# A change to a kernel

A Trainium2 kernel in raw Bass. Each change is traced through the code before it is run; then its result is given, and at the end why.

## The inputs

From the reference program:

~~~python
kernel_name = 'mk_gnn_preln_d1_gnn_r32_9343e1'
~~~

The reference program's inputs, by name, type and shape:

~~~text
x: float32 [3125, 128]
src: int32 [53125]
dst: int32 [53125]
L0_gnn_enc_W: float32 [3, 128, 128]
L0_gnn_enc_b: float32 [3, 128]
L0_gnn_conv_W: float32 [9, 128, 128]
L0_gnn_conv_att_src: float32 [9, 128]
L0_gnn_conv_att_dst: float32 [9, 128]
L0_gnn_conv_b: float32 [9, 128]
L0_gnn_dec_W: float32 [3, 128, 128]
L0_gnn_dec_b: float32 [3, 128]
~~~

## The kernel

This version passes the check below. Parts that the changes do not touch are left out, as marked.

~~~python
import concourse.bass as bass
from concourse import mybir
from collections import namedtuple
from contextlib import ExitStack
F32 = mybir.dt.float32
I32 = mybir.dt.int32
U32 = mybir.dt.uint32
I16 = mybir.dt.int16
BF16 = mybir.dt.bfloat16
ALU = mybir.AluOpType
ACT = mybir.ActivationFunctionType
AX = mybir.AxisListType.X
NODES, FEAT, EDGES, LAYERS = 3125, 128, 53125, 9
SLOPE, LN_EPS, SOFTMAX_EPS = 0.2, 1e-5, 1e-16
LANES = 125
TILES = NODES // LANES
CHUNKS = 5
PER = TILES // CHUNKS
WIDE = PER * LANES
GRAIN = 25
ROWS = EDGES // GRAIN
ROWS_PER_LANE = ROWS // LANES
EDGES_PER_LANE = EDGES // LANES
BLOCK = 20
BLOCKS = -(-NODES // BLOCK)
TURN = 4
LAST_BASE = NODES - BLOCK
LAST_NEW = NODES - BLOCK * (BLOCKS - 1)
HALF = 80
WINDOW = 512
FETCHED = WINDOW - BLOCK
PASSES = WINDOW // 128
CODES = BLOCK * TILES
SHIFT = 12
NOWHERE = (1 << SHIFT) - 1
RING = 4
LEAD = 3
SLOTS = TILES * CHUNKS
TINY = 2.0 ** -64
HUGE = 2.0 ** 64
def gat_program(nc, x, src, dst, enc_W, enc_b, conv_W, att_src, att_dst, conv_b, dec_W, dec_b, out):
    packed_d = nc.dram_tensor("packed_d", [EDGES + FETCHED], I32, kind="Internal").ap()
    firsts_d = nc.dram_tensor("firsts_d", [ROWS], F32, kind="Internal").ap()
    windows_d = nc.dram_tensor("windows_d", [ROWS, FETCHED], I32, kind="Internal").ap()
    counts_d = nc.dram_tensor("counts_d", [LANES, TILES, BLOCKS * BLOCK], F32, kind="Internal").ap()
    overlapping = bass.AP(tensor=packed_d.tensor, offset=0, ap=[[GRAIN, ROWS], [1, FETCHED]])
    top = ExitStack()
    with top:
        def sb(name, shape, dt=F32, stack=top):
            return stack.enter_context(nc.sbuf_tensor(name, shape, dt))
        def sem(name):
            return top.enter_context(nc.semaphore(name))
# ... lines 53 to 56 left out
        psum = top.enter_context(nc.psum_tensor("psum", [128, 8, 512], F32))
# ... lines 58 to 67 left out
def taken(engine, whole, whole_ready, when):
    engine.wait_ge(whole_ready, 1)
    return engine.If(engine.value_load(whole[0:1, 0:1], min_val=0, max_val=1) == when)
def build_counts(nc, src, dst, conv_W, att_src, att_dst, packed_d, firsts_d, windows_d,
                 overlapping, counts, ident, att_cols, whole, whole_ready, psum, sem):
    scope = ExitStack()
    with scope:
        def sb(name, shape, dt=F32, stack=scope):
            return stack.enter_context(nc.sbuf_tensor(name, shape, dt))
# ... lines 77 to 127 left out
        def _(sp):
# ... lines 129 to 140 left out
            sp.wait_ge(firsts_in, 16)
            sp.dma_start(all_firsts[:, :], firsts_d.rearrange("(a j) -> a j", a=1).broadcast_to([HALF, ROWS])).then_inc(firsts_in, 16)
            sp.wait_ge(packed_out, 32)
            sp.dma_start(windows_d[:, :], overlapping).then_inc(windows_out, 16)
        @block.gpsimd
        def _(pool):
            nc.gpsimd.iota(base_i[:, :], [[BLOCK * HALF, 2]], base=0, channel_multiplier=BLOCK).then_inc(pool_setup, 1)
            nc.gpsimd.memset(beyond, NOWHERE << SHIFT).then_inc(pool_setup, 1)
            nc.gpsimd.iota(iota_i[:, :], [[1, CODES]], base=0, channel_multiplier=0,
                           allow_small_or_imprecise_dtypes=True).then_inc(pool_setup, 1)
            nc.gpsimd.iota(lane_numbers[:, :, :], [[1, LANES], [0, PASSES]], base=0, channel_multiplier=0,
                           allow_small_or_imprecise_dtypes=True).then_inc(pool_setup, 1)
            nc.gpsimd.memset(ident[:, :], 0.0).then_inc(pool_setup, 1)
            pool.wait_ge(pool_setup, 5)
# ... lines 155 to 169 left out
        def _(dve):
            done = [0]
            def link(ins):
                done[0] += 1
                ins.then_inc(step, 1)
                dve.wait_ge(step, done[0])
            dve.wait_ge(edges_in, 32)
            nc.vector.tensor_copy(firsts[:, :], edges[:, 1, :].rearrange("p (r g) -> p r g", g=GRAIN)[:, :, 0]).then_inc(firsts_ready, 1)
# ... lines 178 to 188 left out
            nc.vector.tensor_scalar(first_row[:, :], rows_below[:, :], -1.0, 0.0, ALU.add, ALU.max).then_inc(first_row_ready, 1)
            dve.wait_ge(step, done[0])
            nc.vector.memset(product[:, :], 0.0).then_inc(att_step, 1)
            dve.wait_ge(att_step, 1)
# ... lines 193 to 230 left out
            def one_hots(b, odd):
                if not isinstance(b, int) or b > 1:
                    dve.wait_ge(hot_used, PASSES * b - PASSES)
                at = slice(b, b + 1) if isinstance(b, int) else bass.ds(b, 1)
                nc.vector.tensor_tensor(lane_hot[:, odd, :, :], lane_numbers[:, :, :], lane_t[:, at, :].broadcast_to([128, LANES, PASSES]),
                                        ALU.is_equal).then_inc(hot_ready, 1)
                for j in range(PASSES):
                    nc.vector.tensor_scalar(code_hot[:, odd, j, :], iota_i[:, :], code_t[:, j, at], None, ALU.is_equal).then_inc(hot_ready, 1)
            for b in range(TURN):
                one_hots(b, b % 2)
# ... lines 241 to 246 left out
        def _(pe):
            pe.wait_ge(pool_setup, 6)
            for n, part in enumerate((lane_f, code_f)):
                pe.wait_ge(split_ready, n + 1)
                for j in range(PASSES):
                    for k in range(2):
                        at = WINDOW * k + 128 * j
                        last = nc.tensor.transpose(psum[:, 2 * n + j // 2, 256 * (j % 2) + HALF * k:256 * (j % 2) + HALF * (k + 1)],
                                                   part[:, at:at + 128], ident[0:HALF, 0:HALF])
                last.then_inc(turned, 1)
            pe.wait_ge(held_ready, 1)
            nc.tensor.matmul(psum[0:1, 6, 0:2], ones[:, :], held[:, :], start=True, stop=True).then_inc(held_summed, 1)
            def count(b, odd):
                for j in range(PASSES):
                    pe.wait_ge(hot_ready, (PASSES + 1) * b + j + 2)
                    last = nc.tensor.matmul(psum[0:LANES, 4 + odd, 0:CODES], lane_hot[:, odd, :, j], code_hot[:, odd, j, :],
                                            start=j == 0, stop=j == PASSES - 1)
                    last.then_inc(hot_used, 1)
            count(0, 0)
            count(1, 1)
# ... lines 267 to 273 left out
        def _(act):
            for n, part in enumerate((lane_t, code_t)):
                act.wait_ge(turned, n + 1)
                columns_first = part[:, :, :].rearrange("p c j -> p j c") if part is lane_t else part[:, :, :]
                nc.scalar.activation(columns_first.rearrange("p (a b) c -> p a b c", a=2),
                                     psum[:, 2 * n:2 * n + 2, :].rearrange("p a (b c) -> p a b c", b=2)[:, :, :, 0:2 * HALF],
                                     ACT.Copy).then_inc(turned_copied, 1)
            def store(bank, at, first_dst, dsts, number):
                act.wait_ge(hot_used, number * PASSES)
                nc.scalar.activation(counts[:, :, at].rearrange("p t i -> p i t"),
                                     psum[0:LANES, bank, first_dst * TILES:(first_dst + dsts) * TILES].rearrange("p (i t) -> p i t", t=TILES),
                                     ACT.Copy, scale=2.0, bias=-1.0).then_inc(block_stored, 1)
# ... lines 286 to 289 left out
def build_counts_of_any(nc, src, dst, counts_d, whole, whole_ready, psum, sem):
    scope = ExitStack()
    with scope:
        def sb(name, shape, dt=F32):
            return scope.enter_context(nc.sbuf_tensor("any_" + name, shape, dt))
        COLUMNS = EDGES_PER_LANE + TILES
# ... lines 296 to 316 left out
        def _(sp):
            with taken(sp, whole, whole_ready, 0):
                sp.dma_start(dst_i[:, 0:EDGES_PER_LANE], dst.rearrange("(p j) -> p j", p=LANES)).then_inc(edges_in, 16)
                sp.dma_start(src_i[:, 0:EDGES_PER_LANE], src.rearrange("(p j) -> p j", p=LANES)).then_inc(edges_in, 16)
                with sp.Fori(0, BLOCKS) as b:
                    sp.wait_ge(block_copied, b + 1)
                    sp.dma_start(counts_d[:, :, bass.ds(BLOCK * b, BLOCK)], block_counts[:, :, :]).then_inc(block_stored, 16)
                sp.wait_ge(block_stored, 16 * BLOCKS)
        @block.gpsimd
        def _(pool):
            with taken(pool, whole, whole_ready, 0):
                for ends in (src_i, dst_i):
                    nc.gpsimd.iota(ends[:, EDGES_PER_LANE:COLUMNS], [[LANES, TILES]], base=0, channel_multiplier=1).then_inc(loops_set, 1)
                nc.gpsimd.iota(iota_i[:, :], [[1, CODES]], base=0, channel_multiplier=0,
                               allow_small_or_imprecise_dtypes=True).then_inc(loops_set, 1)
        @block.vector
        def _(dve):
            with taken(dve, whole, whole_ready, 0):
                done = [0]
                def link(ins):
                    done[0] += 1
                    ins.then_inc(step, 1)
                    dve.wait_ge(step, done[0])
                dve.wait_ge(edges_in, 32)
                dve.wait_ge(loops_set, 3)
# ... lines 342 to 350 left out
                def one_hots(j):
                    at = slice(j, j + 1) if isinstance(j, int) else bass.ds(j, 1)
                    nc.vector.tensor_scalar(lane_hot[:, :], iota_i[:, 0:LANES], lane_f[:, at], None, ALU.is_equal).then_inc(hot_ready, 1)
                    nc.vector.tensor_scalar(code_hot[:, :], iota_i[:, :], code_f[:, at], None, ALU.is_equal).then_inc(hot_ready, 1)
                def one_block(b):
                    if not isinstance(b, int):
                        dve.wait_ge(hot_used, COLUMNS * b)
                        nc.vector.tensor_scalar(code_f[:, :], code_f[:, :], float(CODES), None, ALU.subtract).then_inc(step, 1)
                        dve.wait_ge(step, b + done[0])
                    one_hots(0)
                    with dve.Fori(1, COLUMNS) as j:
                        dve.wait_ge(hot_used, COLUMNS * b + j)
                        one_hots(j)
                one_block(0)
# ... lines 365 to 367 left out
        def _(pe):
            def add_column(b, j):
                pe.wait_ge(hot_ready, 2 * (COLUMNS * b + j) + 2)
                fixed = isinstance(j, int)
                nc.tensor.matmul(psum[0:LANES, 4, 0:CODES], lane_hot[:, :], code_hot[:, :], start=fixed and j == 0,
                                 stop=fixed and j > 0, skip_group_check=True).then_inc(hot_used, 1)
            def one_block(b):
                if not isinstance(b, int):
                    pe.wait_ge(block_copied, b)
                add_column(b, 0)
                with pe.Fori(1, COLUMNS - 1) as j:
                    add_column(b, j)
                add_column(b, COLUMNS - 1)
# ... lines 381 to 385 left out
        def _(act):
            def one_block(b):
                act.wait_ge(hot_used, COLUMNS * b + COLUMNS)
                if not isinstance(b, int):
                    act.wait_ge(block_stored, 16 * b)
                nc.scalar.activation(block_counts[:, :, :].rearrange("p t i -> p i t"),
                                     psum[0:LANES, 4, 0:CODES].rearrange("p (i t) -> p i t", t=TILES),
                                     ACT.Copy, scale=2.0, bias=-1.0).then_inc(block_copied, 1)
            with taken(act, whole, whole_ready, 0):
                one_block(0)
                with act.Fori(1, BLOCKS) as b:
                    one_block(b)
def network(nc, x, enc_W, enc_b, conv_W, conv_b, dec_W, dec_b, out, counts, counts_d, ident, att_cols,
            whole, whole_ready, psum, sem):
    scope = ExitStack()
    with scope:
        streamed = counts is None
        when = 0 if streamed else 1
        def sb(name, shape, dt=F32):
            return scope.enter_context(nc.sbuf_tensor("any_" + name if streamed else name, shape, dt))
# ... lines 406 to 415 left out
        feat_major = sb("feat_major", [128, WIDE])
# ... lines 417 to 432 left out
        dec_w = spare[:, 0:3 * FEAT].rearrange("p (k n) -> p k n", k=3)
        x_chunk = spare[0:LANES, 384:384 + PER * FEAT]
        result = spare[0:LANES, 1024:1024 + PER * FEAT]
        dec_row = spare[0:1, 1664:1664 + FEAT]
        one_row = spare[0:1, 1800:1800 + LANES]
        if streamed:
            max_tile = sb("max_tile", [LANES, WIDE])
# ... lines 440 to 444 left out
        weights_in = sem("layer_weights_in")
        dec_in = sem("dec_in")
        x_again = sem("x_again")
        stored = sem("stored")
        ones_set = sem("ones_set")
        ln_step = sem("ln_step")
        variance_ready = sem("variance_ready")
        root_ready = sem("root_ready")
        nodes_ready = sem("nodes_ready")
        nodes_turned = sem("nodes_turned")
        feats_ready = sem("feats_ready")
        dense_ready = sem("dense_ready")
        dense_copied = sem("dense_copied")
        hidden_mm = sem("hidden_mm")
        hidden_ready = sem("hidden_ready")
        al_ready = sem("al_ready")
        al_scaled = sem("al_scaled")
        maxed = [sem("maxed_even"), sem("maxed_odd")]
        largest_turned = sem("largest_turned")
        col_step = sem("col_step")
        col_done = sem("col_done")
        cols_ready = sem("cols_ready")
        rows_spread = sem("rows_spread")
        rows_ready = sem("rows_ready")
        distance_ready = sem("distance_ready")
        exponent_ready = sem("exponent_ready")
        clamped = sem("clamped")
        exp_ready = sem("exp_ready")
        weight_ready = sem("weight_ready")
        tile_used = sem("tile_used")
        denom_step = sem("denom_step")
        denom_ready = sem("denom_ready")
        sigmoid_ready = sem("sigmoid_ready")
        result_ready = sem("result_ready")
        block = scope.enter_context(nc.Block())
        SUMS, FINISH, START = 0, 4, 5
        PER_BANK = 512 // LANES
        def piece(bank, i, n=LANES):
            return psum[0:n, bank + i // PER_BANK, LANES * (i % PER_BANK):LANES * (i % PER_BANK) + LANES]
        def sums(even_odd, i, a=0, b=FEAT + 1):
            at = (FEAT + 1) * (i % 3)
            return psum[0:LANES, SUMS + 2 * even_odd + i // 3, at + a:at + b]
        def fresh(second, i, a, b):
            n = 3 - i
            return psum[0:LANES, FINISH + 2 * second + i, 0:n * (FEAT + 2)].rearrange("p (t f) -> p t f", f=FEAT + 2)[:, :, a:b]
        HELD_BACK = PER
        EARLY = TILES - HELD_BACK
        def maxima(ahead, c, first=0, end=TILES):
            return [(ahead, c, t) for t in range(first, end)]
        def in_slots(last_layer):
            own = maxima(0, 1, EARLY) + maxima(0, 2) + maxima(0, 3) + maxima(0, 4)
            done = TILES * (CHUNKS - 1) - 10
            slots = [[] for _ in range(SLOTS)]
            for k, m in enumerate(own):
                slots[k * done // len(own)].append(m)
            if not last_layer:
                for k, m in enumerate(maxima(1, 0, 0, EARLY)):
                    slots[done + k * (SLOTS - 1 - done) // EARLY].append(m)
            return slots
        AT_END = [maxima(1, 1, 0, 2), maxima(1, 1, 2, 11), maxima(1, 0, EARLY), maxima(1, 1, 11, 14), maxima(1, 1, 14, EARLY)]
        BEFORE_LAYERS = [m for c in range(CHUNKS) for to in (0, 1) for m in maxima(0, to, PER * c, PER * c + PER) if (to, c) != (1, CHUNKS - 1)]
        DENOMINATORS, ADD_X = 0, 15
        NEXT_PE, NEXT_ACT = (6, 9), (1, 2, 3, 4, 5, 7, 8, 10, 11, 13)
        DECODER_PE, DECODER_ACT = (4, 7, 10, 13), (1, 1, 2, 2, 3, 5, 5, 8, 8, 11, 11, 14, 14)
        TURN_MAX, COLUMNS, SPREAD, ROWS = 15, 16, 18, TILES - 1 - LEAD
        ENCODER = sorted(((c, stage) for c in range(CHUNKS) for stage in range(5)), key=lambda cs: (2 * cs[0] + cs[1], cs[0]))
        def dense_number(c, stage):
            return [cs for cs in ENCODER if 1 <= cs[1] <= 3].index((c, stage))
        def maxed_at(l, m):
            ahead, c, t = m
            k = following(l) if ahead else l
            return maxed[parity(k, c)], TILES * alike_before(k, c) + t + 1
        node_rows = lambda c: slice(c * WIDE, (c + 1) * WIDE)
        @block.sync
        def _(sp):
            with taken(sp, whole, whole_ready, when):
                for c in range(CHUNKS):
                    sp.dma_start(x_all[:, PER * c:PER * (c + 1), :],
                                 x[node_rows(c), :].rearrange("(t p) f -> p t f", p=LANES)).then_inc(x_in[c], 16)
                sp.dma_start(enc_w, enc_W.rearrange("k i n -> i k n")).then_inc(consts_in, 16)
                sp.dma_start(enc_bias[:, :], enc_b.rearrange("k f -> f k"), allow_slow_non_contiguous=True).then_inc(consts_in, 16)
                sp.dma_start(dec_bias[:, :], dec_b.rearrange("k f -> f k"), allow_slow_non_contiguous=True).then_inc(consts_in, 16)
                sp.dma_start(conv_bias[:, :], conv_b.rearrange("k f -> f k"), allow_slow_non_contiguous=True).then_inc(consts_in, 16)
                def load_tile(tile, loaded, used, count, c, t):
                    sp.wait_ge(used, count)
                    sp.dma_start(tile[:, :], counts_d[:, t, chunk_columns(c)]).then_inc(loaded, 16)
                def load_maxima(l, these, before):
                    for m in these:
                        used, count = maxed_at(l, before) if before else (ones_set, 1)
                        load_tile(max_tile, max_tile_in, used, count, m[1], m[2])
                        before = m
                    return before
                def stream_layer(l):
                    last_layer = isinstance(l.number, int)
                    before = (0, 1, EARLY - 1)
                    for slot, these in enumerate(in_slots(last_layer)):
                        before = load_maxima(l, these, before)
                        load_tile(weigh_tile, weigh_tile_in, tile_used, TILES + SLOTS * l.number + slot, *divmod(slot, TILES))
                        if last_layer and slot % TILES == TILES - 1:
                            c = slot // TILES
                            if c:
                                store_result(c - 1)
                            load_x(c)
                    if not last_layer:
                        load_maxima(l, sum(AT_END, []), before)
                def load_weights(k):
                    at = slice(k, k + 1) if isinstance(k, int) else bass.ds(k, 1)
                    sp.dma_start(weights[:, 0:FEAT], conv_W[at, :, :].rearrange("l k n -> (l k) n")).then_inc(weights_in, 16)
                    sp.dma_start(weights[:, FEAT:FEAT + 2], att_cols[:, at, :].rearrange("p l a -> p (l a)")).then_inc(weights_in, 16)
                def load_x(c):
                    sp.dma_start(x_chunk.rearrange("p (t f) -> p t f", f=FEAT),
                                 x[node_rows(c), :].rearrange("(t p) f -> p t f", p=LANES)).then_inc(x_again, 16)
                def store_result(c):
                    sp.wait_ge(result_ready, c + 1)
                    sp.dma_start(out[node_rows(c), :].rearrange("(t p) f -> p t f", p=LANES),
                                 result.rearrange("p (t f) -> p t f", f=FEAT)).then_inc(stored, 16)
                load_weights(0)
                if streamed:
                    load_maxima(FIRST, BEFORE_LAYERS, None)
                with sp.Fori(0, LAYERS // 2) as pair:
                    for second in range(2):
                        l = Layer(2 * pair + second, second, pair)
                        sp.wait_ge(hidden_mm, CHUNKS * l.number + CHUNKS)
                        load_weights(l.number + 1)
                        if streamed:
                            stream_layer(l)
                sp.wait_ge(tile_used, SLOTS * (LAYERS - 1) + TILES)
                sp.wait_ge(hidden_ready, CHUNKS * LAYERS)
                sp.dma_start(dec_w, dec_W.rearrange("k i n -> i k n")).then_inc(dec_in, 16)
                sp.dma_start(dec_row, dec_b[2:3, :]).then_inc(dec_in, 16)
                if streamed:
                    stream_layer(LAST)
# ... lines 577 to 584 left out
        def _(pool):
            with taken(pool, whole, whole_ready, when):
                nc.gpsimd.memset(hidden[:, 0, :, FEAT:FEAT + 1], 1.0).then_inc(ones_set, 1)
                nc.gpsimd.memset(hidden[:, 1, :, FEAT:FEAT + 1], 1.0).then_inc(ones_set, 1)
                pool.wait_ge(tile_used, SLOTS * (LAYERS - 1) + TILES)
                nc.gpsimd.memset(one_row, 1.0).then_inc(ones_set, 1)
        @block.vector
        def _(dve):
            with taken(dve, whole, whole_ready, when):
                ln = [0]
                def link(ins):
                    ln[0] += 1
                    ins.then_inc(ln_step, 1)
                    dve.wait_ge(ln_step, ln[0])
# ... lines 599 to 613 left out
                def normalise(c):
                    if c > 1:
                        dve.wait_ge(nodes_turned, c - 1)
                    for i in range(PER):
                        t = PER * c + i
                        last = nc.vector.tensor_scalar(nodes[c % 2][:, i, :], x_all[:, t, :], moments[:, t, 0:1],
                                                       spread[:, 1, t:t + 1], ALU.subtract, ALU.mult)
                    last.then_inc(nodes_ready, 1)
                maxima_taken = [0]
                def take_max(l, m, layers_before=None):
# ... lines 624 to 628 left out
                    if t % PER == 0:
                        dve.wait_ge(al_scaled, CHUNKS * k.number + t // PER + 1)
                    if streamed:
                        number = maxima_taken[0] if first_of_all else len(BEFORE_LAYERS) + SLOTS * l.number + maxima_taken[0]
                        dve.wait_ge(max_tile_in, 16 * number + 16)
                    maxima_taken[0] += 1
                    code = max_tile[:, :] if streamed else counts[:, t, chunk_columns(c)]
# ... lines 636 to 639 left out
                    else:
                        dve.wait_ge(done, count - 1)
                        ins = nc.vector.scalar_tensor_tensor(out=own, in0=code, scalar=al_s, in1=own, op0=ALU.min, op1=ALU.max)
                    ins.then_inc(done, 1)
                def columns(l, c):
                    g = step_number(l, c)
# ... lines 646 to 664 left out
                def exponent(l, c, t):
                    g = step_number(l, c)
                    if t == 0:
                        dve.wait_ge(rows_ready, g + 1)
                    dve.wait_ge(distance_ready, TILES * g + t + 1)
                    slot = ring[0:LANES, (TILES * c + t) % RING, :]
                    nc.vector.scalar_tensor_tensor(out=slot, in0=bent_row[:, parity(l, c), :], scalar=al_fifth[:, l.second, t:t + 1],
                                                   in1=slot, op0=ALU.subtract, op1=ALU.min).then_inc(exponent_ready, 1)
                def weigh(l, c, t):
                    g = step_number(l, c)
                    dve.wait_ge(exp_ready, TILES * g + t + 1)
                    slot = ring[0:LANES, (TILES * c + t) % RING, :]
                    if streamed:
                        dve.wait_ge(weigh_tile_in, 16 * (TILES * g + t) + 16)
                    code = weigh_tile[:, :] if streamed else counts[:, t, chunk_columns(c)]
                    nc.vector.scalar_tensor_tensor(out=slot, in0=code, scalar=1.0, in1=slot,
                                                   op0=ALU.add, op1=ALU.mult).then_inc(weight_ready, 1)
                def denominators(l, c):
                    g = step_number(l, c)
                    dve.wait_ge(tile_used, TILES * g + 2 * TILES)
                    dve.wait_ge(nodes_ready, g + CHUNKS)
                    for b, n in ((0, 3), (1, 2)):
                        last = nc.vector.tensor_scalar(
                            denom[:, 3 * b:3 * b + n],
                            psum[0:LANES, SUMS + 2 * parity(l, c) + b, 0:n * (FEAT + 1)].rearrange("p (i f) -> p i f", f=FEAT + 1)[:, :, FEAT],
                            2 * SOFTMAX_EPS, None, ALU.add)
                    last.then_inc(denom_step, 1)
                    dve.wait_ge(denom_step, g + 1)
                    nc.vector.reciprocal(denom[:, :], denom[:, :]).then_inc(denom_ready, 1)
                def add_x(c):
                    dve.wait_ge(sigmoid_ready, c + 1)
                    dve.wait_ge(x_again, 16 * c + 16)
                    nc.vector.tensor_tensor(result, result, x_chunk, ALU.add).then_inc(result_ready, 1)
                def layer(l):
                    last_layer = isinstance(l.number, int)
                    maxima_taken[0] = 0
                    exponent(l, 0, 0)
                    exponent(l, 0, 1)
                    for slot, these in enumerate(in_slots(last_layer)):
                        c, t = divmod(slot, TILES)
                        for m in these:
                            take_max(l, m, True)
                        weigh(l, c, t)
                        if slot + 2 < SLOTS:
                            exponent(l, *divmod(slot + 2, TILES))
                        if c and t == DENOMINATORS:
                            denominators(l, c - 1)
                        if c < CHUNKS - 1 and t == COLUMNS:
                            columns(l, c + 1)
                        if last_layer and c and t == ADD_X:
                            add_x(c - 1)
                    if last_layer:
                        denominators(l, CHUNKS - 1)
                        add_x(CHUNKS - 1)
                        return
                    for n, these in enumerate(AT_END):
                        for m in these:
                            take_max(l, m, True)
                        if n == 0:
                            denominators(l, CHUNKS - 1)
                        if n == 3:
                            columns(following(l), 0)
                normalise(0)
                normalise(1)
                for c in range(CHUNKS):
                    if c + 2 < CHUNKS:
                        normalise(c + 2)
                    for m in BEFORE_LAYERS:
                        if m[2] // PER == c:
                            take_max(FIRST, m)
                columns(FIRST, 0)
                with dve.Fori(0, LAYERS // 2) as pair:
                    for second in range(2):
                        layer(Layer(2 * pair + second, second, pair))
                layer(LAST)
        @block.tensor
        def _(pe):
            with taken(pe, whole, whole_ready, when):
                def turn_nodes(f, rows_read=None, second=0):
                    pe.wait_ge(nodes_ready, f + 1)
                    if rows_read is not None:
                        pe.wait_ge(rows_ready, rows_read)
                    for i in range(PER):
                        last = nc.tensor.transpose(piece(FINISH + 2 * second, i, 128), nodes[second][:, i, :], ident[0:LANES, 0:LANES])
                    last.then_inc(nodes_turned, 1)
                def dense(w, copied, second=0):
                    copied()
                    bank, x_t = FINISH + 2 * second, feats[second]
                    nc.tensor.matmul(psum[:, bank, 0:4 * LANES], w, x_t[:, 0:4 * LANES], start=True, stop=True)
                    nc.tensor.matmul(psum[:, bank + 1, 0:LANES], w, x_t[:, 4 * LANES:WIDE], start=True, stop=True).then_inc(dense_ready, 1)
                def make_hidden(f, k, first, frees_ring=False, second=0):
                    if first:
                        pe.wait_ge(weights_in, 32 * k + 32)
                    for i in range(PER):
                        at = (FEAT + 2) * (i % 3)
                        last = nc.tensor.matmul(psum[0:LANES, FINISH + 2 * second + i // 3, at:at + FEAT + 2],
                                                feats[second][:, LANES * i:LANES * (i + 1)],
                                                weights[:, :], start=True, stop=True)
                        if i == 0 and frees_ring:
                            last.then_inc(tile_used, TILES // CHUNKS)
                    last.then_inc(hidden_mm, 1)
                pe.wait_ge(consts_in, 64)
                for c, stage in ENCODER:
                    if stage == 0:
                        if c > 1:
                            pe.wait_ge(hidden_ready, c - 1)
                        turn_nodes(c, second=c % 2)
                    elif stage == 1:
                        dense(enc_w[:, 0, :], lambda: pe.wait_ge(feats_ready, c + 1), c % 2)
                    elif stage < 4:
                        dense(enc_w[:, stage - 1, :], lambda: pe.wait_ge(dense_copied, dense_number(c, stage - 1) + 1), c % 2)
                    else:
                        pe.wait_ge(dense_copied, dense_number(c, 3) + 1)
                        make_hidden(c, 0, c == 0, frees_ring=True, second=c % 2)
                def turn_largest(l, c):
                    g = step_number(l, c)
                    pe.wait_ge(*maxed_at(l, (0, c, TILES - 1)))
                    if not (isinstance(g, int) and g == 0):
                        pe.wait_ge(rows_ready, g)
                    if isinstance(l.number, int) and l.number == LAYERS - 1:
                        if c > 1:
                            pe.wait_ge(sigmoid_ready, c - 1)
                        pe.wait_ge(hidden_ready, CHUNKS * LAYERS)
                    else:
                        pe.wait_ge(hidden_ready, CHUNKS * (l.number + 1) + max(c - 1, 0))
                    for i in range(PER):
                        last = nc.tensor.transpose(piece(START, i), largest[:, parity(l, c), LANES * i:LANES * (i + 1)], ident[0:LANES, 0:LANES])
                    last.then_inc(largest_turned, 1)
                def spread_rows(l, c):
                    g = step_number(l, c)
                    pe.wait_ge(cols_ready, g + 1)
                    for q in range(2 * PER):
                        last = nc.tensor.transpose(piece(START, q), row_cols[:, q // PER, q % PER:q % PER + 1].broadcast_to([LANES, LANES]),
                                                   ident[0:LANES, 0:LANES])
                        if q % PER_BANK == PER_BANK - 1 or q == 2 * PER - 1:
                            last.then_inc(rows_spread, 1)
                def add_tile(l, c, t):
                    g = step_number(l, c)
                    pe.wait_ge(weight_ready, TILES * g + t + 1)
                    if t == 0:
                        pe.wait_ge(nodes_ready, g + CHUNKS - 1)
                    for i in range(PER):
                        last = nc.tensor.matmul(sums(parity(l, c), i), ring[0:LANES, (TILES * c + t) % RING, LANES * i:LANES * (i + 1)],
                                                hidden[0:LANES, l.second, t, :], start=t == 0 and i % 3 == 0, stop=t == TILES - 1,
                                                skip_group_check=True)
                    last.then_inc(tile_used, 1)
                def rows_used(l, c):
                    return step_number(l, min(c + 1, CHUNKS - 1)) + 1
                def finish_next(l, c):
                    f = step_number(following(l), c)
                    yield lambda: turn_nodes(f, rows_used(l, c))
                    def hid():
                        pe.wait_ge(feats_ready, f + 1)
                        make_hidden(f, l.number + 1, c == 0)
                    yield hid
                def finish_decoder(c):
                    f = LAYERS * CHUNKS + c
                    yield lambda: turn_nodes(f, rows_used(LAST, c))
                    def first():
                        pe.wait_ge(dec_in, 32)
                        dense(dec_w[:, 0, :], lambda: pe.wait_ge(feats_ready, f + 1))
                    yield first
                    yield lambda: dense(dec_w[:, 1, :], lambda: pe.wait_ge(dense_copied, 3 * CHUNKS + 2 * c + 1))
                    def logits():
                        pe.wait_ge(dense_copied, 3 * CHUNKS + 2 * c + 2)
                        pe.wait_ge(ones_set, 3)
                        for i in range(PER):
                            at = psum[0:LANES, FINISH + i // 4, FEAT * (i % 4):FEAT * (i % 4 + 1)]
                            nc.tensor.matmul(at, feat_major[:, LANES * i:LANES * (i + 1)], dec_w[:, 2, :], start=i % 4 == 0, stop=False,
                                             skip_group_check=True)
                            last = nc.tensor.matmul(at, one_row, dec_row, start=False, stop=True, skip_group_check=True)
                        last.then_inc(hidden_mm, 1)
                    yield logits
                def layer(l):
                    last_layer = isinstance(l.number, int)
                    finish = lambda c: list(finish_decoder(c) if last_layer else finish_next(l, c))
                    for slot in range(SLOTS):
                        c, t = divmod(slot, TILES)
                        if t == 0:
                            parts = finish(c - 1) if c else []
                        if parts and t in (DECODER_PE if last_layer else NEXT_PE):
                            parts.pop(0)()
                        if c < CHUNKS - 1 and t == TURN_MAX:
                            turn_largest(l, c + 1)
                        if c < CHUNKS - 1 and t == SPREAD:
                            spread_rows(l, c + 1)
                        add_tile(l, c, t)
                    for part in finish(CHUNKS - 1):
                        part()
                    if not last_layer:
                        turn_largest(following(l), 0)
                        spread_rows(following(l), 0)
                pe.wait_ge(ones_set, 2)
                turn_largest(FIRST, 0)
                spread_rows(FIRST, 0)
                with pe.Fori(0, LAYERS // 2) as pair:
                    for second in range(2):
                        layer(Layer(2 * pair + second, second, pair))
                layer(LAST)
        @block.scalar
        def _(act):
            with taken(act, whole, whole_ready, when):
                def copy_features(func, bias, copied, second):
                    bank = FINISH + 2 * second
                    nc.scalar.activation(feats[second][:, 0:4 * LANES], psum[:, bank, 0:4 * LANES], func, bias=bias)
                    yield
                    nc.scalar.activation(feats[second][:, 4 * LANES:WIDE], psum[:, bank + 1, 0:LANES], func, bias=bias).then_inc(copied, 1)
                    yield
                def copy_feats(f, bias, second=0):
                    act.wait_ge(nodes_turned, f + 1)
                    yield from copy_features(ACT.Relu, bias, feats_ready, second)
                def copy_dense(number, func, bias, second=0):
                    act.wait_ge(dense_ready, number + 1)
                    yield from copy_features(func, bias, dense_copied, second)
                def copy_hidden(k, c, second=0):
                    f = step_number(k, c)
                    al_k, tiny_k, minus_k, fifth_k = (a[:, k.second] for a in (al, al_tiny, al_minus, al_fifth))
                    hidden_k = hidden[0:LANES, k.second]
                    act.wait_ge(hidden_mm, f + 1)
                    for i, n in ((0, 3), (1, 2)):
                        tiles = slice(PER * c + 3 * i, PER * c + 3 * i + n)
                        nc.scalar.activation(al_k[:, tiles, :], fresh(second, i, FEAT, FEAT + 2), ACT.Copy).then_inc(al_ready, 1)
                    own = slice(PER * c, PER * (c + 1))
                    act.wait_ge(al_ready, 2 * f + 2)
                    nc.scalar.mul(tiny_k[:, own], al_k[:, own, 0], TINY)
                    nc.scalar.mul(minus_k[:, own], al_k[:, own, 0], -1.0)
                    nc.scalar.mul(fifth_k[:, own], al_k[:, own, 0], SLOPE).then_inc(al_scaled, 1)
                    yield
                    nc.scalar.activation(hidden_k[:, PER * c:PER * c + 3, 0:FEAT], fresh(second, 0, 0, FEAT), ACT.Copy)
                    yield
                    nc.scalar.activation(hidden_k[:, PER * c + 3:PER * (c + 1), 0:FEAT], fresh(second, 1, 0, FEAT), ACT.Copy).then_inc(hidden_ready, 1)
                    yield
                def run(parts):
                    for _ in parts:
                        pass
                act.wait_ge(consts_in, 64)
                act.wait_ge(variance_ready, 1)
                nc.scalar.activation(spread[:, 1, :], spread[:, 0, :], ACT.Sqrt).then_inc(root_ready, 1)
                for c, stage in ENCODER:
                    if stage == 0:
                        run(copy_feats(c, 0.0, c % 2))
                    elif stage < 4:
                        run(copy_dense(dense_number(c, stage), ACT.Relu if stage < 3 else ACT.Identity,
                                       enc_bias[:, stage - 1:stage], c % 2))
                    else:
                        run(copy_hidden(FIRST, c, c % 2))
                def copy_rows(l, c):
                    g = step_number(l, c)
                    if not (isinstance(g, int) and g == 0):
                        act.wait_ge(distance_ready, TILES * g)
                    bent = bent_row[:, parity(l, c), :]
# ... lines 916 to 921 left out
                    last = nc.scalar.activation(bent[:, 3 * LANES:WIDE], psum[0:LANES, START + 2, 0:2 * LANES], ACT.Copy)
                    last.then_inc(rows_ready, 1)
                def distance(l, c, t):
                    slot = TILES * c + t
                    act.wait_ge(tile_used, TILES + SLOTS * l.number + max(slot - RING + 1, 0))
                    if t == 0:
                        act.wait_ge(rows_ready, step_number(l, c) + 1)
                    nc.scalar.activation(ring[0:LANES, (TILES * c + t) % RING, :], top_row[:, :], ACT.Identity,
                                         bias=al_minus[:, l.second, t:t + 1]).then_inc(distance_ready, 1)
                def clamp(l, c, t):
                    g = step_number(l, c)
                    act.wait_ge(exponent_ready, TILES * g + t + 1)
                    slot = ring[0:LANES, (TILES * c + t) % RING, :]
                    nc.scalar.activation(slot, slot, ACT.Relu).then_inc(clamped, 1)
                def exp(l, c, t):
                    g = step_number(l, c)
                    act.wait_ge(clamped, TILES * g + t + 1)
                    slot = ring[0:LANES, (TILES * c + t) % RING, :]
                    nc.scalar.activation(slot, slot, ACT.Exp, scale=-1.0).then_inc(exp_ready, 1)
                def divide(l, c):
                    g = step_number(l, c)
                    act.wait_ge(denom_ready, g + 1)
                    act.wait_ge(nodes_turned, g + CHUNKS)
                    for i in range(PER):
                        last = nc.scalar.activation(node_major[:, i, :], sums(parity(l, c), i, 0, FEAT), ACT.Copy, scale=denom[:, i:i + 1])
                        if i < PER - 1:
                            yield
                    last.then_inc(nodes_ready, 1)
                    yield
                def finish_next(l, c):
                    yield from divide(l, c)
                    yield from copy_feats(step_number(following(l), c), conv_bias[:, bass.ds(l.number, 1)])
                    yield from copy_hidden(following(l), c)
                def finish_decoder(c):
                    yield from divide(LAST, c)
                    yield from copy_feats(LAYERS * CHUNKS + c, conv_bias[:, LAYERS - 1:LAYERS])
                    for k in range(2):
                        yield from copy_dense(3 * CHUNKS + 2 * c + k, ACT.Relu, dec_bias[:, k:k + 1])
                    act.wait_ge(hidden_mm, LAYERS * CHUNKS + c + 1)
                    act.wait_ge(dec_in, 32)
                    if c:
                        act.wait_ge(stored, 16 * c)
                    nc.scalar.activation(result[:, 0:4 * FEAT], psum[0:LANES, FINISH, 0:4 * FEAT], ACT.Sigmoid)
                    yield
                    nc.scalar.activation(result[:, 4 * FEAT:5 * FEAT], psum[0:LANES, FINISH + 1, 0:FEAT], ACT.Sigmoid).then_inc(sigmoid_ready, 1)
                    yield
                def layer(l):
                    last_layer = isinstance(l.number, int)
                    finish = lambda c: finish_decoder(c) if last_layer else finish_next(l, c)
                    for slot in range(LEAD):
                        distance(l, *divmod(slot, TILES))
                    clamp(l, 0, 0)
                    for slot in range(SLOTS):
                        c, t = divmod(slot, TILES)
                        exp(l, c, t)
                        if slot + 1 < SLOTS:
                            clamp(l, *divmod(slot + 1, TILES))
                        if slot + LEAD < SLOTS:
                            distance(l, *divmod(slot + LEAD, TILES))
                        if c and t == 0:
                            parts = finish(c - 1)
                        if c:
                            for _ in range((DECODER_ACT if last_layer else NEXT_ACT).count(t)):
                                next(parts)
                        if c < CHUNKS - 1 and t == ROWS:
                            copy_rows(l, c + 1)
                    run(finish(CHUNKS - 1))
                    if not last_layer:
                        copy_rows(following(l), 0)
# ... lines 991 to 996 left out
FIRST, LAST = Layer(0, 0, 0), Layer(LAYERS - 1, 0, LAYERS // 2)
def following(l):
    return Layer(l.number + 1, 1 - l.second, l.pair + l.second)
def step_number(l, c):
    return CHUNKS * l.number + c
def parity(l, c):
    return (CHUNKS * l.second + c) % 2
def alike_before(l, c):
    return CHUNKS * l.pair + (CHUNKS * l.second + c) // 2
def tile_range(c):
    return slice(PER * c, PER * (c + 1))
def chunk_columns(c):
    return slice(WIDE * c, WIDE * (c + 1))
_INS = ["x", "src", "dst", "L0_gnn_enc_W", "L0_gnn_enc_b", "L0_gnn_conv_W", "L0_gnn_conv_att_src",
        "L0_gnn_conv_att_dst", "L0_gnn_conv_b", "L0_gnn_dec_W", "L0_gnn_dec_b"]
def kernel(**inputs):
# ... lines 1013 to 1018 left out
    for name in _INS:
        a = _np.ascontiguousarray(inputs[name])
        arrays[f"in_{name}"] = a
        args.append(nc.dram_tensor(f"in_{name}", a.shape, _mybir.dt.from_np(a.dtype), kind="ExternalInput").ap())
    args.append(nc.dram_tensor("out_0", (NODES, FEAT), F32, kind="ExternalOutput").ap())
# ... lines 1024 to 1028 left out
~~~

## The check

Each version is built for the chip and then run in the instruction-level simulator with its race detector on. The run must end, and the outputs must be finite and agree with the reference within bounds. A version can fail by a data race, a semaphore race, a deadlock, NaN or inf, wrong values, a read of memory that it has not written, or a refusal by the build. The simulator fills memory that was never written with NaN and refuses most reads of bytes that still belong to an earlier tile.

## Change 1, to the kernel above

~~~diff
--- before.py
+++ after.py
@@ -493,20 +493,20 @@
             return [(ahead, c, t) for t in range(first, end)]
         def in_slots(last_layer):
             own = maxima(0, 1, EARLY) + maxima(0, 2) + maxima(0, 3) + maxima(0, 4)
-            done = TILES * (CHUNKS - 1) - 10
+            done = TILES * (CHUNKS - 1) - 9
             slots = [[] for _ in range(SLOTS)]
             for k, m in enumerate(own):
                 slots[k * done // len(own)].append(m)
             if not last_layer:
                 for k, m in enumerate(maxima(1, 0, 0, EARLY)):
-                    slots[done + k * (SLOTS - 1 - done) // EARLY].append(m)
+                    slots[done + 2 + k * (SLOTS - 3 - done) // EARLY].append(m)
             return slots
         AT_END = [maxima(1, 1, 0, 2), maxima(1, 1, 2, 11), maxima(1, 0, EARLY), maxima(1, 1, 11, 14), maxima(1, 1, 14, EARLY)]
-        BEFORE_LAYERS = [m for c in range(CHUNKS) for to in (0, 1) for m in maxima(0, to, PER * c, PER * c + PER) if (to, c) != (1, CHUNKS - 1)]
+        BEFORE_LAYERS = [(0, to, t) for t in range(TILES) for to in (0, 1) if to == 0 or t < EARLY]
         DENOMINATORS, ADD_X = 0, 15
-        NEXT_PE, NEXT_ACT = (6, 9), (1, 2, 3, 4, 5, 7, 8, 10, 11, 13)
+        NEXT_PE, NEXT_ACT = (4, 7, 8, 9, 10, 11), (1, 1, 2, 2, 3, 5, 6, 12, 13, 14)
         DECODER_PE, DECODER_ACT = (4, 7, 10, 13), (1, 1, 2, 2, 3, 5, 5, 8, 8, 11, 11, 14, 14)
-        TURN_MAX, COLUMNS, SPREAD, ROWS = 15, 16, 18, TILES - 1 - LEAD
+        TURN_MAX, COLUMNS, SPREAD, ROWS = 17, 18, (19, 20, 21), TILES - 1 - LEAD
         ENCODER = sorted(((c, stage) for c in range(CHUNKS) for stage in range(5)), key=lambda cs: (2 * cs[0] + cs[1], cs[0]))
         def dense_number(c, stage):
             return [cs for cs in ENCODER if 1 <= cs[1] <= 3].index((c, stage))
@@ -762,7 +762,13 @@
                                                 weights[:, :], start=True, stop=True)
                         if i == 0 and frees_ring:
                             last.then_inc(tile_used, TILES // CHUNKS)
+                        if i < PER - 1:
+                            yield
                     last.then_inc(hidden_mm, 1)
+                    yield
+                def run(parts):
+                    for _ in parts:
+                        pass
                 pe.wait_ge(consts_in, 64)
                 for c, stage in ENCODER:
                     if stage == 0:
@@ -775,7 +781,7 @@
                         dense(enc_w[:, stage - 1, :], lambda: pe.wait_ge(dense_copied, dense_number(c, stage - 1) + 1), c % 2)
                     else:
                         pe.wait_ge(dense_copied, dense_number(c, 3) + 1)
-                        make_hidden(c, 0, c == 0, frees_ring=True, second=c % 2)
+                        run(make_hidden(c, 0, c == 0, frees_ring=True, second=c % 2))
                 def turn_largest(l, c):
                     g = step_number(l, c)
                     pe.wait_ge(*maxed_at(l, (0, c, TILES - 1)))
@@ -798,6 +804,7 @@
                                                    ident[0:LANES, 0:LANES])
                         if q % PER_BANK == PER_BANK - 1 or q == 2 * PER - 1:
                             last.then_inc(rows_spread, 1)
+                            yield
                 def add_tile(l, c, t):
                     g = step_number(l, c)
                     pe.wait_ge(weight_ready, TILES * g + t + 1)
@@ -812,51 +819,50 @@
                     return step_number(l, min(c + 1, CHUNKS - 1)) + 1
                 def finish_next(l, c):
                     f = step_number(following(l), c)
-                    yield lambda: turn_nodes(f, rows_used(l, c))
-                    def hid():
-                        pe.wait_ge(feats_ready, f + 1)
-                        make_hidden(f, l.number + 1, c == 0)
-                    yield hid
+                    turn_nodes(f, rows_used(l, c))
+                    yield
+                    pe.wait_ge(feats_ready, f + 1)
+                    yield from make_hidden(f, l.number + 1, c == 0)
                 def finish_decoder(c):
                     f = LAYERS * CHUNKS + c
-                    yield lambda: turn_nodes(f, rows_used(LAST, c))
-                    def first():
-                        pe.wait_ge(dec_in, 32)
-                        dense(dec_w[:, 0, :], lambda: pe.wait_ge(feats_ready, f + 1))
-                    yield first
-                    yield lambda: dense(dec_w[:, 1, :], lambda: pe.wait_ge(dense_copied, 3 * CHUNKS + 2 * c + 1))
-                    def logits():
-                        pe.wait_ge(dense_copied, 3 * CHUNKS + 2 * c + 2)
-                        pe.wait_ge(ones_set, 3)
-                        for i in range(PER):
-                            at = psum[0:LANES, FINISH + i // 4, FEAT * (i % 4):FEAT * (i % 4 + 1)]
-                            nc.tensor.matmul(at, feat_major[:, LANES * i:LANES * (i + 1)], dec_w[:, 2, :], start=i % 4 == 0, stop=False,
-                                             skip_group_check=True)
-                            last = nc.tensor.matmul(at, one_row, dec_row, start=False, stop=True, skip_group_check=True)
-                        last.then_inc(hidden_mm, 1)
-                    yield logits
+                    turn_nodes(f, rows_used(LAST, c))
+                    yield
+                    pe.wait_ge(dec_in, 32)
+                    dense(dec_w[:, 0, :], lambda: pe.wait_ge(feats_ready, f + 1))
+                    yield
+                    dense(dec_w[:, 1, :], lambda: pe.wait_ge(dense_copied, 3 * CHUNKS + 2 * c + 1))
+                    yield
+                    pe.wait_ge(dense_copied, 3 * CHUNKS + 2 * c + 2)
+                    pe.wait_ge(ones_set, 3)
+                    for i in range(PER):
+                        at = psum[0:LANES, FINISH + i // 4, FEAT * (i % 4):FEAT * (i % 4 + 1)]
+                        nc.tensor.matmul(at, feat_major[:, LANES * i:LANES * (i + 1)], dec_w[:, 2, :], start=i % 4 == 0, stop=False,
+                                         skip_group_check=True)
+                        last = nc.tensor.matmul(at, one_row, dec_row, start=False, stop=True, skip_group_check=True)
+                    last.then_inc(hidden_mm, 1)
+                    yield
                 def layer(l):
                     last_layer = isinstance(l.number, int)
-                    finish = lambda c: list(finish_decoder(c) if last_layer else finish_next(l, c))
+                    finish = lambda c: finish_decoder(c) if last_layer else finish_next(l, c)
                     for slot in range(SLOTS):
                         c, t = divmod(slot, TILES)
-                        if t == 0:
-                            parts = finish(c - 1) if c else []
-                        if parts and t in (DECODER_PE if last_layer else NEXT_PE):
-                            parts.pop(0)()
+                        if c and t == 0:
+                            parts = finish(c - 1)
+                        if c and t in (DECODER_PE if last_layer else NEXT_PE):
+                            next(parts)
                         if c < CHUNKS - 1 and t == TURN_MAX:
                             turn_largest(l, c + 1)
-                        if c < CHUNKS - 1 and t == SPREAD:
-                            spread_rows(l, c + 1)
+                            spreading = spread_rows(l, c + 1)
+                        if c < CHUNKS - 1 and t in SPREAD:
+                            next(spreading)
                         add_tile(l, c, t)
-                    for part in finish(CHUNKS - 1):
-                        part()
+                    run(finish(CHUNKS - 1))
                     if not last_layer:
                         turn_largest(following(l), 0)
-                        spread_rows(following(l), 0)
+                        run(spread_rows(following(l), 0))
                 pe.wait_ge(ones_set, 2)
                 turn_largest(FIRST, 0)
-                spread_rows(FIRST, 0)
+                run(spread_rows(FIRST, 0))
                 with pe.Fori(0, LAYERS // 2) as pair:
                     for second in range(2):
                         layer(Layer(2 * pair + second, second, pair))
~~~

### Trace

1. The diff, hunk by hunk.
 - `in_slots`: `done` goes from 90 to 91; the ahead maxima start at `done + 2` with span `SLOTS - 3 - done`. This touches `largest`, the two `maxed` semaphores and the `max_tile` load order.
 - `BEFORE_LAYERS`: chunk-0 and chunk-1 maxima alternate tile by tile.
 - `NEXT_PE`, `NEXT_ACT`, `TURN_MAX`, `COLUMNS`, `SPREAD`: new positions. They touch banks 4 to 7, `nodes_turned`, `feats_ready`, `hidden_mm`, `largest_turned`, `cols_ready` and `rows_spread`.
 - `make_hidden` and `spread_rows` become generators; PE gains a `run`; `finish_next` and `finish_decoder` yield directly.
 - PE `layer` steps these with `next`.

2. Generators silently not run? `make_hidden` is called in the encoder under `run(...)` and in `finish_next` under `yield from`. `spread_rows` is called under `run` twice and stepped in `layer`. PE `run` is defined before the encoder loop uses it. No bare call remains.

3. Do the counts of `next` match the yields? `make_hidden` yields after i=0..3 and once after `last.then_inc(hidden_mm, 1)`: 5. With the yield after `turn_nodes` that is 6, and `NEXT_PE` has 6 entries. Matmul i=4 and its increment run on the sixth `next`, at t=11. The decoder yields 4 times for 4 slots. `spread_rows` has q=0..9 with `PER_BANK` 4, so it yields at q=3, 7, 9, which gives 3 for slots 19, 20, 21. On ACT, `divide` yields 5, `copy_feats` 2, `copy_hidden` 3: 10, and `NEXT_ACT` lists 10. None raises StopIteration and none leaves work behind.

4. `in_slots` by hand. `EARLY` is 20, so `own` has 5+75=80 entries at `k * 91 // 80`. Chunk 1 is k=0..4, slots 0..4. Chunk 2 is k=5..29, slots 5..32. Chunk 3 is k=30..54, slots 34..61. Chunk 4 is k=55..79, slots 62..89. The DVE reaches `columns(l, c+1)` at slots 18, 43, 68, 93, and PE reaches `turn_largest` at 17, 42, 67, 92. Each chunk's maxima precede those points, chunk 4 by three slots. The ahead list is `93 + k * 31 // 20`, from 93 to 93+29=122, inside 125 slots.

5. Can a maximum overwrite a `largest` half not yet turned? Chunk 3 shares chunk 1's half and starts at slot 34, after `columns(l, 1)` at 18, which comes behind chunk 1's turn on the printed scheme (the body of `columns` is left out). Chunk 4 starts at 62, after `columns(l, 2)` at 43. The next layer's chunk 0 has chunk 3's parity: (5·second+3)%2 equals (5·(1−second))%2. It starts at 93, after 68. The next chunk 1 shares chunk 4's half and runs in `AT_END`, after 93. The distances hold. Part of `take_max` is left out, but its printed wait `done, count - 1` still counts in tile order per parity.

6. Is the new `BEFORE_LAYERS` consumed in the order it is loaded? It now runs (0,0,0),(0,1,0),(0,0,1),... to t=19, then (0,0,20..24): 45 entries, the same set as before. The DVE filters by `m[2] // PER == c`; since t rises through the list, filtering preserves list order, which matches SP's `load_maxima`. Each parity's semaphore still rises by t. The last entry is (0,0,24), as before. `al_scaled` is awaited at each t divisible by 5, at t//5+1, after the same `normalise` calls. No new dependence arises.

7. Do ahead maxima wait on something behind them? k=15 (t=15) lies at slot 93+23=116 and needs `al_scaled` for chunk 3 of the next layer. ACT issues that in chunk 4 at t=12, slot 112, after `hidden_mm` from PE slot 111, which needs only `add_tile(110)`. The DVE has issued `weigh(115)` by then. For t=10, k=10 is slot 108 and the producer is slot 87. No cycle.

8. One middle chunk across engines. The DVE issues denominators at t=0 after `exponent` of t=2. ACT divides at 1,1,2,2,3; its distance at slot 3 is tile 6, needing adds through 2. PE turns at 4, before `add_tile(4)`. ACT copies features at 5 and 6. PE starts hidden at 7 on `feats_ready`; at ACT slot 6, distance 9 needs only adds through 5. PE ends hidden at 11. ACT slot 12 first issues distance 15, needing adds through 11, which PE issues right after the hidden part. `copy_hidden` then waits on `hidden_mm`, already reachable, and finishes at 14. Every wait points to an earlier instruction.

9. The tail of the chunk. PE slot 17 waits `hidden_ready` of `CHUNKS * (l.number + 1) + max(c - 1, 0)`, produced at ACT slot 14. The DVE runs `columns` at 18 after `exponent` of 20. PE spreads at 19, 20, 21. ACT slot 21 does exp 21, clamp 22 and distance 24, which needs adds through 20; then `copy_rows`. The third spread part precedes `add_tile(21)`, so it does not need ACT's exp 22. Clamp 22 needs `exponent` 22, issued at DVE slot 20. Distance for the next chunk's t=0 is at slot 22, after `copy_rows`. No deadlock in this order; `copy_rows`' middle lines are left out.

10. PSUM banks. `make_hidden` writes banks 4 and 5; `turn_largest` writes 5 and 6; spreads write 5, 6, 7. Does stretching hidden over five slots collide on bank 5? `turn_nodes` first waits `rows_ready` from `rows_used`, so ACT has read the earlier spread. `turn_largest` waits `hidden_ready`, incremented on ACT's last read of bank 5. The interleaved `add_tile` matmuls use banks 0 to 3, so their `start` clears other banks: the Trainium skill's PSUM page limits the clear to the 2 KiB bank written. Each hidden matmul is a complete group with `start=True`, so later clears lose nothing.

11. Are `weights` and `feats` held through the stretched read? `load_weights` waits `hidden_mm` for all five chunks, incremented on the last matmul; the TensorE page states that matmuls complete in program order. ACT rewrites `feats` only after the next `nodes_turned`, a later PE instruction. Both close.

12. Last layer. `turn_largest` waits `sigmoid_ready` of c-1, produced at ACT t=14, before PE slot 17. `add_x` at DVE t=15 precedes `columns` at 18. The decoder's bodies keep their waits; `f` and `c` are evaluated inside the consumed generator. The streamed network uses the same lists on SP and DVE, so its loads still match.

13. Weighing: no fault was found. The riskiest new access is the hidden matmuls in banks 4 and 5 spread across slots 7 to 11, with `turn_largest` then writing bank 5; it is closed by `pe.wait_ge(hidden_ready, CHUNKS * (l.number + 1) + max(c - 1, 0))`. The remaining doubt lies in the unseen lines of `columns`, `copy_rows` and `take_max`. The forecast is a pass.

Verdict before the run: it passes the check (chance of passing: 93 in 100).

### Result

The version passed the check.

## Why change 1 passed

A near version deadlocked:

~~~text
DeadlockException: Deadlock detected!
simulate(): machine quiescent with 20 timeline(s) still parked — deadlock:
  core 0 I-13034: parked on SemWait { wait: SyncWait { sync_type: semaphore, id: 142, ant_name: Some("hidden_ready"), wait_mode: sem_ge_reg, wait_value: None, wait_reg: Some("PE_tmp_13031") }, receive_overhead_ns: 29 }
  core 0 I-19914: parked on SemWait { wait: SyncWait { sync_type: semaphore, id: 158, ant_name: Some("tile_used"), wait_mode: sem_ge_reg, wait_value: None, wait_reg: Some("Activation_tmp_19911") }, receive_overhead_ns: 8 }
[cut]
~~~

From that version to this one:

~~~diff
--- before.py
+++ after.py
@@ -505,7 +505,7 @@
         BEFORE_LAYERS = [(0, to, t) for t in range(TILES) for to in (0, 1) if to == 0 or t < EARLY]
         DENOMINATORS, ADD_X = 0, 15
-        NEXT_PE, NEXT_ACT = (6, 9, 10, 11, 12, 13), (1, 2, 3, 4, 5, 7, 8, 14, 15, 16)
+        NEXT_PE, NEXT_ACT = (4, 7, 8, 9, 10, 11), (1, 1, 2, 2, 3, 5, 6, 12, 13, 14)
         DECODER_PE, DECODER_ACT = (4, 7, 10, 13), (1, 1, 2, 2, 3, 5, 5, 8, 8, 11, 11, 14, 14)
-        TURN_MAX, COLUMNS, SPREAD, ROWS = 15, 16, (17, 18, 19), TILES - 1 - LEAD
+        TURN_MAX, COLUMNS, SPREAD, ROWS = 17, 18, (19, 20, 21), TILES - 1 - LEAD
         ENCODER = sorted(((c, stage) for c in range(CHUNKS) for stage in range(5)), key=lambda cs: (2 * cs[0] + cs[1], cs[0]))
         def dense_number(c, stage):
~~~

The place that decides it is PE's `turn_largest(l, c + 1)` during chunk c. For a layer that is not last it waits for `hidden_ready` at `CHUNKS * (l.number + 1) + c`, which needs ACT's last part of `finish(c - 1)`.

ACT reaches that part at slot t only after `distance` of t+3, whose `tile_used` wait needs t adds of the chunk. PE, waiting before `add_tile` of slot `TURN_MAX`, has made exactly `TURN_MAX` adds. From these code lines, the last `NEXT_ACT` entry must not exceed `TURN_MAX`.

The near version had last entry 16 and `TURN_MAX` 15. PE stopped with 15 adds (tiles 0 to 14), while ACT at slot 16 needed tile 15 for `distance` 19. Neither could move. The message names both waits: `hidden_ready` with a PE register and `tile_used` with an Activation register. The cut list does not print chunk or slot, so that placing is likely.

Here `NEXT_ACT` ends at 14 and `TURN_MAX` is 17. ACT's slot 14 needs 14 adds, and PE has made 17. The five matmuls of `make_hidden`, now stretched over PE slots 7 to 11, end before ACT reads them at 12.

On a chip. No chip run of this version is shown, and a pass in the simulator leaves that open.

The trace in hindsight. The forecast was right. Step 9 decided it: PE slot 17 waits on a `hidden_ready` made at ACT slot 14, and step 8 had shown ACT getting that far. Its figures recount correctly: `distance` 15 at slot 12 needs adds through 11, and PE issues `add_tile(11)` just after the last hidden part. 

Steps 5 and 9 rested partly on left-out lines of `take_max`, `columns` and `copy_rows`. The pass supports their reading for the branch of `taken` that the run took, and which one is not printed; the other branch is not run. Step 13 named `hidden_ready` as the line that protects bank 5, and the near version shows that the same wait is also where the deadlock sat.

To carry over. When slots of an interleaved schedule move, count for each cross-engine wait how many `add_tile` calls PE has issued before it, and how many ACT needs, through its ring waits, before it makes the awaited increment.
